# Cross-attention block with quantised operands, projection, normalisation and feed-forward

A Trainium2 kernel in raw Bass, and a series of changes to it. Each change is traced through the code, then its result is given.

The kernel runs in phases: identities, feed-forward weight quantisation, query projection, key and value projection, value quantisation, attention, output projection with normalisation, and feed-forward. Each phase opens a block in which the engines that it uses, among sync, tensor, vector, scalar and gpsimd, run their own code, mostly loops over tiles of 128 rows. Buffers of one to four slots in SBUF and PSUM pass tiles between the engines, and semaphores that count finished tiles order each writer against each reader. On the vector engine a `Steps` object counts increments of `steps_sem`, so that each dependent instruction waits for the one before it. DMAs add 16 to their semaphores, and the two key-staging slots have one store semaphore each.

## The inputs

The reference program's inputs, by name, type and shape:

~~~text
x: float32 [4, 512, 512]
ctx_2048: float32 [4, 1601, 512]
L0_xattn_Wq: float32 [512, 512]
L0_xattn_bq: float32 [512]
L0_xattn_Wkv: float32 [512, 1024]
L0_xattn_bkv: float32 [1024]
L0_xattn_Wp: float32 [512, 512]
L0_xattn_bp: float32 [512]
L0_ffn_ln_w: float32 [512]
L0_ffn_ln_b: float32 [512]
L0_ffn_W1: float32 [2048, 512]
L0_ffn_b1: float32 [2048]
L0_ffn_W2: float32 [512, 2048]
L0_ffn_b2: float32 [512]
~~~

## The kernel

This version passes the check below. Parts that the changes do not touch are left out, as marked.

~~~python
import math
from contextlib import ExitStack
import concourse.bass as bass
from concourse import mybir
F32 = mybir.dt.float32
BF16 = mybir.dt.bfloat16
FP16 = mybir.dt.float16
I32 = mybir.dt.int32
ALU = mybir.AluOpType
ACT = mybir.ActivationFunctionType
AX = mybir.AxisListType
ds = bass.ds
P = 128
BANK = 512
ROUND = 1.5 * 2.0 ** 23
EPS = 1e-5
TINY_SCALE = 1e-8
MX = 32
MX_FLOOR = 2.0 ** -119
class Steps:
    def __init__(self, eng, sem, base=0):
        self.eng, self.sem, self.value = eng, sem, base
    def then_wait(self, ins):
        ins.then_inc(self.sem, 1)
        self.value = self.value + 1
        self.eng.wait_ge(self.sem, self.value)
def settle(eng, sem):
    eng.sem_inc(sem, 1)
class Phase:
# ... lines 30 to 36 left out
    def sb(self, name, shape, dt=F32):
        return self.stack.enter_context(self.nc.sbuf_tensor(f"{self.name}_{name}", shape, dt))
    def ps(self, name, shape, dt=F32):
        return self.stack.enter_context(self.nc.psum_tensor(f"{self.name}_{name}", shape, dt))
    def sem(self, name):
        return self.stack.enter_context(self.nc.semaphore(f"{self.name}_{name}"))
    def block(self):
        return self.stack.enter_context(self.nc.Block())
# ... lines 45 to 61 left out
        def _(pool):
            for m in (ident, ident16, identf):
                nc.gpsimd.memset(m[:], 0.0).then_inc(cleared, 1)
            pool.wait_ge(cleared, 3)
            for m in (ident, ident16, identf):
                nc.gpsimd.affine_select(out=m[:], in_=m[:], compare_op=ALU.not_equal, fill=1.0, base=0,
                                        pattern=[[-1, P]], channel_multiplier=1).then_inc(done, 1)
            pool.wait_ge(done, 3)
def project_queries(nc, A, identf, ident, qscale, neg_qscale, q_dram):
    T, C, H, HD = A.T, A.C, A.H, A.HD
    NT, CC = T // P, C // P
    LOADS = 4
    with Phase(nc, "q") as ph:
# ... lines 75 to 100 left out
        def _(sp):
            xv = A.x.rearrange("(t p) c -> p t c", p=P)
            n = NT // LOADS
            for i in range(LOADS):
                sp.dma_start(x[:, i * n:(i + 1) * n, :], xv[:, i * n:(i + 1) * n, :]).then_inc(x_loaded, 16)
            sp.dma_start(wq[:], A.wq.rearrange("(j p) n -> p j n", p=P)).then_inc(w_loaded, 16)
            sp.dma_start(bq[:], A.bq.partition_broadcast(P)).then_inc(w_loaded, 16)
            with sp.Fori(0, NT) as t:
                sp.wait_ge(qiT_copied, t + 1)
                settle(sp, sp_passed)
                sp.dma_start(q_dram.rearrange("(j p) t -> p j t", p=P)[:, :, ds(t * P, P)],
                             qiT[:, t % 2]).then_inc(q_stored, 16)
            sp.wait_ge(q_stored, 16 * NT)
        @block.vector
        def _(dve):
            dve.wait_ge(x_loaded, 16 * LOADS)
            with dve.Fori(0, NT) as t:
                nc.vector.bn_stats(stats[:, t, :], x[:, t, :]).then_inc(steps_sem, 1)
            dve.wait_ge(steps_sem, NT)
            steps = Steps(dve, steps_sem, NT)
            join_moments(nc, steps, stats[:], mean[:], var_eps[:], rec[:], C)
# ... lines 122 to 128 left out
            steps.then_wait(nc.vector.reciprocal(rstd[:], rec[:]))
            base = steps.value
            def normalise(t):
                nc.vector.tensor_scalar(xn[:, t % 2, :], x[:, t, :], mean[:, ds(t, 1)], rstd[:, ds(t, 1)],
                                        ALU.subtract, ALU.mult).then_inc(xn_ready, 1)
            def quantise(t):
                steps = Steps(dve, steps_sem, t * 6 + base)
                dve.wait_ge(qi_ready, t)
                dve.wait_ge(q_ready, t + 1)
                nc.vector.tensor_tensor(qf[:], ps_q[:, t % 2, :], bq[:], ALU.add).then_inc(q_taken, 1)
                dve.wait_ge(q_taken, t + 1)
                steps.then_wait(nc.vector.tensor_reduce(amax[:], qh, AX.X, ALU.max, apply_absolute_value=True))
                steps.then_wait(nc.vector.tensor_scalar(amax[:], amax[:], HD ** -0.5, 1.0 / 127.0,
                                                        ALU.mult, ALU.mult))
                nc.vector.tensor_scalar(neg_qscale[:, t, :], amax[:], TINY_SCALE, -1.0, ALU.max, ALU.mult)
                nc.vector.tensor_scalar(qscale[:, t, :], amax[:], TINY_SCALE, None, ALU.max)
                steps.then_wait(nc.vector.tensor_scalar(inv[:], amax[:], TINY_SCALE, None, ALU.max))
                steps.then_wait(nc.vector.reciprocal(inv[:], inv[:]))
                steps.then_wait(nc.vector.tensor_scalar(inv[:], inv[:], HD ** -0.5, None, ALU.mult))
                steps.then_wait(nc.vector.tensor_tensor(qh, qh, over(inv[:], HD), ALU.mult))
                dve.wait_ge(qiT_ready, t)
                nc.vector.tensor_scalar(qi[:], qf[:], ROUND, ROUND, ALU.add, ALU.subtract).then_inc(qi_ready, 1)
            normalise(0)
            normalise(1)
            dve.wait_ge(w_loaded, 32)
            with dve.Fori(0, NT - 2) as t:
                dve.wait_ge(xT_ready, t + 1)
                normalise(t + 2)
                quantise(t)
            quantise(NT - 2)
            quantise(NT - 1)
        @block.scalar
        def _(act):
            act.wait_ge(var_ready, 1)
            nc.scalar.activation(root[:], var_eps[:], ACT.Sqrt).then_inc(root_ready, 1)
            def copy_x(t):
                act.wait_ge(xT_ready, t + 1)
                nc.scalar.activation(xnT[:, t % 2], ps_x[:], ACT.Copy).then_inc(xT_copied, 1)
            def copy_q(t):
                act.wait_ge(q_stored, t * 16)
                act.wait_ge(qiT_ready, t + 1)
                nc.scalar.activation(qiT[:, t % 2], ps_t[:], ACT.Copy).then_inc(qiT_copied, 1)
            copy_x(0)
            copy_x(1)
            with act.Fori(0, NT - 2) as t:
                act.wait_ge(q_ready, t + 1)
                copy_x(t + 2)
                copy_q(t)
            copy_q(NT - 2)
            copy_q(NT - 1)
        @block.tensor
        def _(pe):
            def turn_x(t, u):
                pe.wait_ge(xn_ready, t + 1)
                pe.wait_ge(xT_copied, t)
                for j in range(CC):
                    last = nc.tensor.transpose(ps_x[:, j, :], xn[:, u, j * P:(j + 1) * P], identf[:])
                last.then_inc(xT_ready, 1)
            def project(t, u):
                pe.wait_ge(xT_copied, t + 1)
                for j in range(CC):
                    last = nc.tensor.matmul(ps_q[:, u, :], xnT[:, u, j, :], wq[:, j, :],
                                            start=(j == 0), stop=(j == CC - 1))
                last.then_inc(q_ready, 1)
            def turn_q(t):
                pe.wait_ge(qi_ready, t + 1)
                pe.wait_ge(qiT_copied, t)
                for j in range(CC):
                    last = nc.tensor.transpose(ps_t[:, j, :], qi[:, j * P:(j + 1) * P], ident[:])
                last.then_inc(qiT_ready, 1)
            pe.wait_ge(w_loaded, 32)
            for t in range(2):
                turn_x(t, t)
                project(t, t)
            with pe.Fori(0, NT // 2 - 1) as i:
                for u in range(2):
                    t = 2 * i + u
                    turn_x(t + 2, u)
                    pe.wait_ge(q_taken, t + 1)
                    project(t + 2, u)
                    turn_q(t)
            turn_q(NT - 2)
            turn_q(NT - 1)
def mx_quantise(nc, steps, work, power, top, magic, source, out):
    blocks = lambda ap: ap.rearrange("p (b k) -> p b k", k=MX)
    steps.then_wait(nc.vector.tensor_reduce(power, blocks(source), AX.X, ALU.max, apply_absolute_value=True))
    steps.then_wait(nc.vector.tensor_scalar(power, power, MX_FLOOR, None, ALU.max))
    bits = power.bitcast(I32)
    steps.then_wait(nc.vector.tensor_scalar(bits, bits, 0x7F800000, None, ALU.bitwise_and))
    nc.vector.tensor_scalar(top, power, 127.0 / 64.0, None, ALU.mult)
    steps.then_wait(nc.vector.tensor_scalar(magic, power, ROUND / 64.0, None, ALU.mult))
# ... lines 220 to 222 left out
def quantise_ffn_weights(nc, A, ident, w1_dram, w2_dram):
    C, F = A.C, A.F
    CC, FC = C // P, F // P
    N = FC * C
    B = N // MX
    with Phase(nc, "w") as ph:
# ... lines 229 to 234 left out
        GROUP = 8
# ... lines 236 to 244 left out
        def _(sp):
            sp.dma_start(w[0][:].rearrange("p (i c) -> p i c", c=C),
                         A.w1.rearrange("(i p) c -> p i c", p=P)).then_inc(loaded[0], 16)
            sp.dma_start(w[1][:].rearrange("p (i c) -> p i c", c=F),
                         A.w2.rearrange("(i p) c -> p i c", p=P)).then_inc(loaded[1], 16)
            for m, dram in enumerate((w1_dram, w2_dram)):
                sp.wait_ge(copied, (m + 1) * len(groups) // 2)
                sp.dma_start(dram, wT[m][:]).then_inc(stored, 16)
            sp.wait_ge(stored, 32)
        @block.vector
        def _(dve):
            steps = Steps(dve, steps_sem)
            for m in range(2):
                dve.wait_ge(loaded[m], 16)
                mx_quantise(nc, steps, w[m][:], power[:, m, :], top[:, m, :], magic[:, m, :], w[m][:],
                            wi[m][:]).then_inc(wi_ready, 1)
        @block.tensor
        def _(pe):
            for g, group in enumerate(groups):
                pe.wait_ge(wi_ready, group[0][0] + 1)
                if g >= 4:
                    pe.wait_ge(copied, g - 3)
                for n, (m, src, _dst) in enumerate(group):
                    last = nc.tensor.transpose(ps_t[:, g % 4, n, :], wi[m][:, src:src + P], ident[:])
                last.then_inc(turned, 1)
        @block.scalar
        def _(act):
            for g, group in enumerate(groups):
                m, _src, dst = group[0]
                act.wait_ge(turned, g + 1)
                nc.scalar.activation(wT[m][:, dst:dst + GROUP * P].rearrange("p (n k) -> p n k", k=P),
                                     ps_t[:, g % 4], ACT.Copy).then_inc(copied, 1)
def project_keys_values(nc, A, identf, ident, v32, vmax, k_dram):
    K, C, H, HD = A.K, A.C, A.H, A.HD
    CC = C // P
    NT = -(-K // P)
    FULL = K // P
    REST = K - FULL * P
    GROUP = 5
    GROUPS = FULL // GROUP
    assert NT == FULL + 1 and FULL % GROUP == 0 and GROUPS % 2 == 0
    with Phase(nc, "kv") as ph:
        wkv = ph.sb("wkv", [P, CC, 2 * C])
        bkv = ph.sb("bkv", [P, 2 * C])
        ctx = ph.sb("ctx", [P, 2, GROUP, C])
        ctxT = ph.sb("ctxT", [P, 2, CC, P])
        kf = ph.sb("kf", [P, C])
# ... lines 292 to 297 left out
        parts = ph.sb("parts", [P, 3, C], BF16)
        stage = ph.sb("stage", [P, 2, 3 * CC, GROUP * P], BF16)
        ps_c = ph.ps("ps_c", [P, CC, P])
        ps_k = ph.ps("ps_k", [P, 2, C])
        ps_v = ph.ps("ps_v", [P, 2, C])
        ps_t = ph.ps("ps_t", [P, 2, 8, P], BF16)
        w_loaded = ph.sem("w_loaded")
        c_loaded = ph.sem("ctx_loaded")
        steps_sem = ph.sem("vector_steps")
        cT_ready, cT_copied = ph.sem("cT_ready"), ph.sem("cT_copied")
        k_ready, k_taken, v_ready, v_taken = (ph.sem(n) for n in ("k_ready", "k_taken", "v_ready", "v_taken"))
        kq_ready, hi_ready, rest_ready, mid_ready = (
            ph.sem(n) for n in ("kq_ready", "hi_ready", "rest_ready", "mid_ready"))
        lo_ready, vabs_ready, vmax_done = ph.sem("lo_ready"), ph.sem("vabs_ready"), ph.sem("vmax_done")
        kT_ready, kT_copied, k_stored = ph.sem("kT_ready"), ph.sem("kT_copied"), [ph.sem("even_stored"), ph.sem("odd_stored")]
        sp_passed = ph.sem("sp_passed")
        block = ph.block()
        def rows(t):
            return REST if isinstance(t, int) and t == FULL else P
        def heads(ap):
            return ap.rearrange("p (h d) -> p h d", d=HD)
        @block.sync
        def _(sp):
            def load(g):
                sp.dma_start(ctx[:, g % 2], A.ctx[ds(g * (GROUP * P), GROUP * P), :].rearrange(
                    "(i p) c -> p i c", p=P)).then_inc(c_loaded, 16)
            def store(g, gu):
                sp.wait_ge(kT_copied, GROUP * g + GROUP)
                settle(sp, sp_passed)
                sp.dma_start(k_cols[:, :, ds(g * (GROUP * P), GROUP * P)], stage[:, gu]).then_inc(k_stored[gu], 16)
            k_cols = k_dram.rearrange("s (j p) n -> p (s j) n", p=P)
            load(0)
            sp.dma_start(wkv[:], A.wkv.rearrange("(j p) n -> p j n", p=P)).then_inc(w_loaded, 16)
            sp.dma_start(bkv[:], A.bkv.partition_broadcast(P)).then_inc(w_loaded, 16)
            sp.wait_ge(c_loaded, 16)
            load(1)
            with sp.Fori(0, GROUPS // 2 - 1) as i:
                for gu in range(2):
                    g = 2 * i + gu
                    sp.wait_ge(c_loaded, g * 16 + 32)
                    sp.wait_ge(cT_ready, GROUP * g + GROUP)
                    settle(sp, sp_passed)
                    load(g + 2)
                    store(g, gu)
            sp.wait_ge(c_loaded, 16 * GROUPS)
            sp.wait_ge(cT_ready, GROUP * (GROUPS - 1))
            sp.dma_start(ctx[0:REST, GROUPS % 2, 0, :], A.ctx[FULL * P:K, :]).then_inc(c_loaded, 16)
            store(GROUPS - 2, 0)
            store(GROUPS - 1, 1)
            sp.wait_ge(kT_copied, NT)
            sp.dma_start(k_cols[:, :, FULL * P:K], stage[:, 0, :, 0:REST]).then_inc(k_stored[0], 16)
            sp.wait_ge(k_stored[0], 16 * (GROUPS // 2 + 1))
            sp.wait_ge(k_stored[1], 16 * (GROUPS // 2))
        @block.gpsimd
        def _(pool):
            def low_part(t):
                r = rows(t)
                pool.wait_ge(mid_ready, t + 1)
                nc.gpsimd.tensor_tensor(parts[0:r, 2, :], rest1[0:r, :], parts[0:r, 1, :],
                                        ALU.subtract).then_inc(lo_ready, 1)
            with pool.Fori(0, FULL) as t:
                low_part(t)
            low_part(FULL)
        @block.tensor
        def _(pe):
            def turn_ctx(g, gu, i):
                t = g * GROUP + i
                r = rows(t)
                if i == 0:
                    pe.wait_ge(c_loaded, g * 16 + 16)
                if not isinstance(t, int) or t:
                    pe.wait_ge(cT_copied, t)
                for j in range(CC):
                    last = nc.tensor.transpose(ps_c[:, j, 0:r], ctx[0:r, gu, i, j * P:(j + 1) * P],
                                               identf[0:r, 0:r])
                last.then_inc(cT_ready, 1)
            def project(t, u, first=False):
                r = rows(t)
                pe.wait_ge(cT_copied, t + 1)
                for ps, ready, taken, col in ((ps_k, k_ready, k_taken, 0), (ps_v, v_ready, v_taken, C)):
                    if not first:
                        pe.wait_ge(taken, t - 1)
                    for j in range(CC):
                        last = nc.tensor.matmul(ps[0:r, u, :], ctxT[:, u, j, 0:r],
                                                wkv[:, j, col:col + C], start=(j == 0), stop=(j == CC - 1))
                    last.then_inc(ready, 1)
            def turn_parts(t):
                r = rows(t)
                pe.wait_ge(lo_ready, t + 1)
                pe.wait_ge(kT_copied, t)
                for n in range(3 * CC):
                    last = nc.tensor.transpose(ps_t[:, n // 8, n % 8, 0:r],
                                               parts[0:r, n // CC, (n % CC) * P:(n % CC + 1) * P], ident[0:r, 0:r])
                last.then_inc(kT_ready, 1)
            def group(g, gu, first=False):
                for i in range(GROUP):
                    t = g * GROUP + i
                    turn_ctx(g, gu, i + 1) if i + 1 < GROUP else turn_ctx(g + 1, 1 - gu, 0)
                    project(t, (gu + i) % 2, first=first and i < 1)
                    if not (first and i == 0):
                        turn_parts(t - 1)
# ... lines 399 to 409 left out
        def _(dve):
            nc.vector.memset(vmax[:], 0.0).then_inc(vmax_done, 1)
            dve.wait_ge(w_loaded, 32)
            def split(t):
                r = rows(t)
                steps = Steps(dve, steps_sem, t * 5)
# ... lines 416 to 418 left out
                steps.then_wait(nc.vector.tensor_reduce(amax[0:r, :], heads(kf[0:r, :]), AX.X, ALU.max,
                                                        apply_absolute_value=True))
                steps.then_wait(nc.vector.tensor_scalar(kscale[0:r, :], amax[0:r, :], 1.0 / 127.0, TINY_SCALE,
                                                        ALU.mult, ALU.max))
# ... lines 423 to 431 left out
                                        ALU.add).then_inc(v_taken, 1)
                dve.wait_ge(kq_ready, t + 1)
                dve.wait_ge(hi_ready, t + 1)
                dve.wait_ge(lo_ready, t)
                nc.vector.tensor_tensor(rest1[0:r, :], kq[0:r, :], parts[0:r, 0, :],
                                        ALU.subtract).then_inc(rest_ready, 1)
                dve.wait_ge(vabs_ready, t + 1)
                dve.wait_ge(vmax_done, t + 1)
                nc.vector.tensor_tensor(vmax[0:r, :], vmax[0:r, :], vabs[0:r, :], ALU.max).then_inc(vmax_done, 1)
            with dve.Fori(0, FULL) as t:
                split(t)
            split(FULL)
        @block.scalar
        def _(act):
            def copy_c(t):
                act.wait_ge(cT_ready, t + 1)
                nc.scalar.activation(ctxT[:, t % 2, :, 0:rows(t)], ps_c[:, :, 0:rows(t)],
                                     ACT.Copy).then_inc(cT_copied, 1)
            def parts_of(t):
                r = rows(t)
                act.wait_ge(kq_ready, t + 1)
                act.wait_ge(kT_ready, t)
                nc.scalar.activation(parts[0:r, 0, :], kq[0:r, :], ACT.Copy).then_inc(hi_ready, 1)
                act.wait_ge(v_taken, t + 1)
                act.wait_ge(vmax_done, t + 1)
                nc.scalar.activation(vabs[0:r, :], v32[0:r, t, :], ACT.Abs).then_inc(vabs_ready, 1)
                act.wait_ge(rest_ready, t + 1)
                nc.scalar.activation(parts[0:r, 1, :], rest1[0:r, :], ACT.Copy).then_inc(mid_ready, 1)
            def copy_parts(t, slot, col):
                r = rows(t)
                act.wait_ge(kT_ready, t + 1)
                nc.scalar.activation(stage[:, slot, 0:8, col:col + r], ps_t[:, 0, :, 0:r], ACT.Copy)
                nc.scalar.activation(stage[:, slot, 8:12, col:col + r], ps_t[:, 1, 0:4, 0:r],
                                     ACT.Copy).then_inc(kT_copied, 1)
            def group(half, gu, last=False):
                g = 2 * half + gu
                act.wait_ge(k_stored[gu], half * 16)
                for i in range(GROUP):
                    t = g * GROUP + i
                    parts_of(t)
                    if not (last and i == GROUP - 1):
                        copy_c(t + 2)
                    copy_parts(t, gu, i * P)
            copy_c(0)
            copy_c(1)
            with act.Fori(0, GROUPS // 2 - 1) as half:
                group(half, 0)
                group(half, 1)
            group(GROUPS // 2 - 1, 0)
            group(GROUPS // 2 - 1, 1, last=True)
            parts_of(FULL)
            act.wait_ge(k_stored[0], 16 * (GROUPS // 2))
            copy_parts(FULL, 0, 0)
def quantise_values(nc, A, v32, v_scale, v_int):
    K, C = A.K, A.C
    NT = -(-K // P)
    FULL = K // P
    REST = K - FULL * P
    GROUP = 5
    with Phase(nc, "v") as ph:
        inv = ph.sb("inv", [P, C])
        reduced, steps_sem = ph.sem("reduced"), ph.sem("vector_steps")
        scaled_ready, rounded = ph.sem("scaled_ready"), ph.sem("rounded")
        block = ph.block()
        @block.gpsimd
        def _(pool):
            nc.gpsimd.partition_all_reduce(v_scale[:], v_scale[:], P, bass.bass_isa.ReduceOp.max).then_inc(reduced, 1)
        @block.vector
        def _(dve):
            steps = Steps(dve, steps_sem)
            steps.then_wait(nc.vector.memset(v_int[:, FULL, :], 0.0))
            dve.wait_ge(reduced, 1)
            steps.then_wait(nc.vector.tensor_scalar(v_scale[:], v_scale[:], 1.0 / 127.0, TINY_SCALE,
                                                    ALU.mult, ALU.max))
            steps.then_wait(nc.vector.reciprocal(inv[:], v_scale[:]))
            def scale(g):
                tile = v32[:, ds(g * GROUP, GROUP), :]
                nc.vector.tensor_tensor(tile, tile,
                                        inv[:].unsqueeze(1).to_broadcast([P, GROUP, C]),
# ... lines 511 to 519 left out
            round_(FULL // GROUP - 1)
            steps.then_wait(nc.vector.tensor_tensor(v32[0:REST, FULL, :], v32[0:REST, FULL, :], inv[0:REST, :],
                                                    ALU.mult))
            steps.then_wait(nc.vector.tensor_scalar(v_int[0:REST, FULL, :], v32[0:REST, FULL, :], ROUND, ROUND,
                                                    ALU.add, ALU.subtract))
def attention(nc, A, ident16, arena, q_dram, k_dram, qscale, neg_qscale, v_int, v_scale, attn):
    T, K, C, H, HD = A.T, A.K, A.C, A.H, A.HD
    QT = T // P
    ROWS = H * QT
    KT = -(-K // P)
    NCH = 7
# ... lines 531 to 534 left out
    CHUNK = 2 * BANK
    assert sum(tiles) == KT and max(size) <= CHUNK and sum(size) == K
    PAIR = 2 * NCH
    LAG = 9
    OFFSET = 1024.0
    ON_ACT = (1, 3, 5)
# ... lines 541 to 552 left out
    with Phase(nc, "a") as ph:
# ... lines 554 to 575 left out
        NA = len(ON_ACT)
        def wait_copied(eng, row, c):
            if c in ON_ACT:
                eng.wait_ge(copied_s, row * NA + ON_ACT.index(c) + 1)
            else:
                eng.wait_ge(copied_v, row * (NCH - NA) + [x for x in range(NCH) if x not in ON_ACT].index(c) + 1)
        def steps_of(pair, body):
            for s in range(PAIR):
# ... lines 584 to 593 left out
        def _(sp):
            def load(h, slot):
                for s in range(3):
                    sp.dma_start(k_parts[s * HD:(s + 1) * HD, slot, :],
                                 k_dram[s, ds(h * HD, HD), :]).then_inc(head_loaded[slot], 16)
                    sp.dma_start(q_rep[s * HD:(s + 1) * HD, slot, :],
                                 q_dram[ds(h * HD, HD), :]).then_inc(head_loaded[slot], 16)
            load(0, 0)
            load(1, 1)
            with sp.Fori(1, H // 2) as i:
                for slot in range(2):
                    sp.wait_ge(scores_ready, (2 * i + slot - 1) * (QT * NCH))
                    settle(sp, sp_passed)
                    load(2 * i + slot, slot)
        @block.tensor
        def _(pe):
            def scores(pair, s, skip_wait=False):
                row, u, c = pair * 2 + s // NCH, s // NCH, s % NCH
                b = s % 2
                slot = row // QT % 2
                token = row % QT
                if not skip_wait:
                    pe.wait_ge(exp_done, pair * PAIR + (s - 1))
                q = q_rep[0:3 * HD, slot, ds(token * P, P)]
# ... lines 618 to 622 left out
                last.then_inc(scores_ready, 1)
            def turn(pair, s):
                chunk = late(pair, s, LAG)
                if chunk is None:
                    return
                row, u, c = chunk
                pe.wait_ge(rounded, row * NCH + c + 1)
                b = (s - LAG) % 2
                if not (isinstance(row, int) and row * NCH + c < 2):
                    wait_copied(pe, row if c >= 2 else row - 1, (c - 2) % NCH)
                slot = 3 if c == NCH - 1 else c % 3
                for j in range(tiles[c]):
                    last = nc.tensor.transpose(ps_t[:, b, j, :], n16[:, slot, j * P:(j + 1) * P], ident16[:])
                last.then_inc(transposed, 1)
# ... lines 637 to 652 left out
            def pair_of_rows(pair):
                for s in range(PAIR):
                    row = pair * 2 + s // NCH
                    if isinstance(pair, int) and pair == 0 and s == 0:
                        pe.wait_ge(head_loaded[0], 96)
                    scores(pair, s, skip_wait=isinstance(pair, int) and pair == 0 and s < 2)
                    turn(pair, s)
                    values(pair, s)
            PP = QT // 2
# ... lines 662 to 677 left out
        def _(dve):
            def maximum(pair, s):
# ... lines 680 to 684 left out
                if c == NCH - 1:
                    dve.wait_ge(max_ready, pair * PAIR + (s + 1))
                    nc.vector.tensor_reduce(neg_row_max[:, u:u + 1], neg_max[:, u, :], AX.X,
                                            ALU.min).then_inc(row_max_ready, 1)
            def copy(pair, s):
                chunk = late(pair, s, LAG)
                if chunk is None or chunk[2] in ON_ACT:
                    return
                row, u, c = chunk
                b = (s - LAG) % 2
                dve.wait_ge(transposed, row * NCH + c + 1)
                if not (isinstance(row, int) and row * NCH + c < 2):
                    dve.wait_ge(values_done, row * NCH + (c - 1))
                n = tiles[c] * P
                nc.vector.tensor_scalar(nT[:, b, 0:n], ps_t[:, b, 0:tiles[c], :].rearrange("p j k -> p (j k)"),
                                        -OFFSET, None, ALU.add).then_inc(copied_v, 1)
# ... lines 701 to 708 left out
            def take_output(pair, s):
# ... lines 710 to 713 left out
                dve.wait_ge(values_done, row * NCH + NCH)
                nc.vector.tensor_copy(attn[:, row % QT, ds(row // QT * HD, HD)], ps_o[:, u, 0:HD]).then_inc(o_taken, 1)
            def pair_of_rows(pair):
                for s in range(PAIR):
# ... lines 718 to 741 left out
        def _(act):
            def exponent(pair, s):
# ... lines 744 to 756 left out
                nc.scalar.activation(e[:, u, start[c]:start[c] + size[c]], ps_s[:, s % 2, 0:size[c]], ACT.Exp,
                                     scale=qscale[:, row % QT, ds(row // QT, 1)], bias=neg_max[:, u, c:c + 1],
                                     accum_out=sums[:, u, c:c + 1]).then_inc(exp_done, 1)
            def copy(pair, s):
                chunk = late(pair, s, LAG)
                if chunk is None or chunk[2] not in ON_ACT:
                    return
                row, u, c = chunk
                b = (s - LAG) % 2
                act.wait_ge(transposed, row * NCH + c + 1)
                if not (isinstance(row, int) and row * NCH + c < 2):
                    act.wait_ge(values_done, row * NCH + (c - 1))
                n = tiles[c] * P
                nc.scalar.activation(nT[:, b, 0:n], ps_t[:, b, 0:tiles[c], :].rearrange("p j k -> p (j k)"),
                                     ACT.Copy, bias=-OFFSET).then_inc(copied_s, 1)
# ... lines 772 to 781 left out
        def _(pool):
            nc.gpsimd.memset(n16[:, 3, size[NCH - 1]:CHUNK], OFFSET).then_inc(pad_done, 1)
            pool.wait_ge(pad_done, 1)
            def quantise(row, u, first=False):
                pool.wait_ge(factor_ready, row + 1)
                if not first:
# ... lines 788 to 807 left out
def project_and_normalise(nc, A, identf, ident, attn, v_scale, x1, resid, hT):
    T, C = A.T, A.C
    NT, CC, B = T // P, C // P, C // MX
    with Phase(nc, "o") as ph:
# ... lines 812 to 835 left out
        def _(sp):
            sp.dma_start(wp[:], A.wp.rearrange("(j p) n -> p j n", p=P)).then_inc(w_loaded, 16)
            for sb, dram in ((bp, A.bp), (ln_w, A.ln_w), (ln_b, A.ln_b)):
                sp.dma_start(sb[:], dram.partition_broadcast(P)).then_inc(w_loaded, 16)
            with sp.Fori(0, 2) as t:
                sp.dma_start(xb[:, ds(2 * t, 2), :], A.x[ds(t * (2 * P), 2 * P), :].rearrange(
                    "(i p) c -> p i c", p=P)).then_inc(x_loaded, 16)
                sp.wait_ge(x_loaded, t * 16 + 16)
                settle(sp, sp_passed)
            with sp.Fori(2, NT // 2) as t:
                sp.wait_ge(x1_ready, 2 * t - 2)
                settle(sp, sp_passed)
                sp.dma_start(xb[:, ds(t % 2 * 2, 2), :], A.x[ds(t * (2 * P), 2 * P), :].rearrange(
                    "(i p) c -> p i c", p=P)).then_inc(x_loaded, 16)
                sp.wait_ge(x_loaded, t * 16 + 16)
                settle(sp, sp_passed)
        @block.gpsimd
        def _(pool):
            pool.wait_ge(w_loaded, 64)
            for i in range(2):
                nc.gpsimd.tensor_tensor(scaled[:, i, :], attn[:, i, :], v_scale[:], ALU.mult).then_inc(scaled_ready, 1)
            def add_bias(t):
                pool.wait_ge(x_loaded, t * 16 + 16)
                for i in range(2):
                    nc.gpsimd.tensor_tensor(xb[:, (t % 2) * 2 + i, :], xb[:, (t % 2) * 2 + i, :], bp[:],
                                            ALU.add).then_inc(xb_ready, 1)
            with pool.Fori(0, NT // 2 - 1) as t:
                add_bias(t)
                for i in range(2):
                    pool.wait_ge(aT_ready, 2 * t + (i + 1))
                    nc.gpsimd.tensor_tensor(scaled[:, i, :], attn[:, 2 * t + (i + 2), :], v_scale[:],
                                            ALU.mult).then_inc(scaled_ready, 1)
            add_bias(NT // 2 - 1)
        @block.tensor
        def _(pe):
            def turn(t, u):
                pe.wait_ge(scaled_ready, t + 1)
                for j in range(CC):
                    last = nc.tensor.transpose(ps_a[:, u, j, :], scaled[:, u, j * P:(j + 1) * P], identf[:])
                last.then_inc(aT_ready, 1)
            def project(t, u):
                pe.wait_ge(aT_copied, t + 1)
                for j in range(CC):
                    last = nc.tensor.matmul(ps_p[:, u, :], aT[:, u, j, :], wp[:, j, :],
                                            start=(j == 0), stop=(j == CC - 1))
                last.then_inc(p_ready, 1)
            pe.wait_ge(w_loaded, 64)
            for t in range(2):
                turn(t, t)
            for t in range(2):
                project(t, t)
            with pe.Fori(0, NT // 2 - 1) as i:
                for u in range(2):
                    t = 2 * i + u
                    turn(t + 2, u)
                    pe.wait_ge(x1_ready, t + 1)
                    project(t + 2, u)
            with pe.Fori(0, NT) as t:
                pe.wait_ge(hq_ready, t + 1)
                pe.wait_ge(hT_copied, t)
                for j in range(CC):
                    last = nc.tensor.transpose(ps_h[:, j, :], hq[:, j * P:(j + 1) * P], ident[:])
                last.then_inc(hT_ready, 1)
        @block.scalar
        def _(act):
            def copy(t):
                act.wait_ge(aT_ready, t + 1)
                nc.scalar.activation(aT[:, t % 2], ps_a[:, t % 2], ACT.Copy).then_inc(aT_copied, 1)
            copy(0)
            copy(1)
            with act.Fori(0, NT - 2) as t:
                act.wait_ge(p_ready, t + 1)
                copy(t + 2)
            for n in range(2):
                act.wait_ge(var_ready, n + 1)
                nc.scalar.activation(root[:, n, :], var_eps[:, n, :], ACT.Sqrt).then_inc(root_ready, 1)
            with act.Fori(0, NT) as t:
                act.wait_ge(hT_ready, t + 1)
                nc.scalar.activation(hT[:, :, ds(t * P, P)], ps_h[:], ACT.Copy).then_inc(hT_copied, 1)
        @block.vector
        def _(dve):
            def moments(n, base):
                steps = Steps(dve, steps_sem, base)
                join_moments(nc, steps, stats[:, n], mean[:, n, :], var_eps[:, n, :], rec[:, n, :], C)
                nc.vector.tensor_scalar(var_eps[:, n, :], var_eps[:, n, :], EPS, None, ALU.add).then_inc(var_ready, 1)
# ... lines 921 to 929 left out
            with dve.Fori(0, NT) as t:
# ... lines 931 to 933 left out
                dve.wait_ge(x1_ready, t + 1)
                nc.vector.bn_stats(stats[:, 0, t, :], x1[:, t, :]).then_inc(steps_sem, 1)
            dve.wait_ge(steps_sem, NT)
            base = moments(0, NT)
            with dve.Fori(0, NT) as t:
                nc.vector.tensor_scalar(resid[:, t, :], x1[:, t, :], mean[:, 0, ds(t, 1)], rstd[:, 0, ds(t, 1)],
                                        ALU.subtract, ALU.mult).then_inc(resid_ready, 1)
                dve.wait_ge(resid_ready, t + 1)
                nc.vector.bn_stats(stats[:, 1, t, :], resid[:, t, :]).then_inc(steps_sem, 1)
            dve.wait_ge(steps_sem, base + NT)
            base = moments(1, base + NT)
            dve.wait_ge(w_loaded, 64)
            with dve.Fori(0, NT) as t:
                steps = Steps(dve, steps_sem, t * 9 + base)
                steps.then_wait(nc.vector.tensor_scalar(hf[:], resid[:, t, :], mean[:, 1, ds(t, 1)],
                                                        rstd[:, 1, ds(t, 1)], ALU.subtract, ALU.mult))
                steps.then_wait(nc.vector.tensor_tensor(hf[:], hf[:], ln_w[:], ALU.mult))
# ... lines 951 to 954 left out
def feed_forward(nc, A, ident, x1, resid, hT, w1T, w2T, w1_dram, w2_dram, out):
    T, C, F = A.T, A.C, A.F
    NT, CC, FC, B = T // P, C // P, F // P, F // MX
    NB = F // BANK
    with Phase(nc, "f") as ph:
        BR = 96
# ... lines 961 to 982 left out
        def _(sp):
            sp.dma_start(bias[:, 0:F], A.b1.partition_broadcast(BR)).then_inc(w_loaded, 16)
            sp.dma_start(bias[:, F:F + C], A.b2.partition_broadcast(BR)).then_inc(w_loaded, 16)
            sp.dma_start(w1T, w1_dram).then_inc(w_loaded, 16)
            sp.dma_start(w2T, w2_dram).then_inc(w_loaded, 16)
            with sp.Fori(0, NT) as t:
                sp.wait_ge(o_ready, t + 1)
                settle(sp, sp_passed)
                sp.dma_start(out[ds(t * P, P), :], o[:, t % 2, :]).then_inc(o_stored, 16)
            sp.wait_ge(o_stored, 16 * NT)
        @block.tensor
        def _(pe):
            w1 = w1T.rearrange("p (j o) -> p j o", o=F)
            w2 = w2T.rearrange("p (j o) -> p j o", o=C)
            def up(t):
                for n in range(NB):
                    nc.tensor.matmul(ps_h[:, n, :], ones[:], parts[:, n * BANK:(n + 1) * BANK], start=True, stop=False)
                    for j in range(CC):
                        last = nc.tensor.matmul(ps_h[:, n, :], hT[:, j, ds(t * P, P)],
                                                w1[:, j, n * BANK:(n + 1) * BANK], start=False, stop=(j == CC - 1))
                last.then_inc(pre_ready, 1)
            def down(t):
                pe.wait_ge(gq_ready, t + 1)
                pe.wait_ge(gT_copied, t)
                for j in range(FC):
                    last = nc.tensor.transpose(ps_g[:, j // 8, j % 8, :], gq[:, j * P:(j + 1) * P], ident[:])
                last.then_inc(gT_ready, 1)
                pe.wait_ge(y_taken, t)
                nc.tensor.matmul(ps_y[:], ones[:], parts[:, F:F + C], start=True, stop=False)
                pe.wait_ge(gT_copied, t + 1)
                for j in range(FC):
                    last = nc.tensor.matmul(ps_y[:], gT[:, j, :], w2[:, j, :], start=False, stop=(j == FC - 1))
                last.then_inc(y_ready, 1)
            pe.wait_ge(w_loaded, 64)
            pe.wait_ge(parts_ready, 1)
            up(0)
            with pe.Fori(0, NT - 1) as t:
                pe.wait_ge(pre_done, t + 1)
                up(t + 1)
                down(t)
            down(NT - 1)
        @block.scalar
        def _(act):
            def activate(t):
                act.wait_ge(g_ready, t)
                act.wait_ge(pre_ready, t + 1)
                nc.scalar.activation(pre[:], ps_h[:].rearrange("p n k -> p (n k)"), ACT.Copy).then_inc(pre_done, 1)
                act.wait_ge(pre_done, t + 1)
                nc.scalar.activation(g[:, t % 2, :], pre[:], ACT.Gelu_apprx_tanh).then_inc(g_ready, 1)
            def copy(t):
                act.wait_ge(gT_ready, t + 1)
                act.wait_ge(y_ready, t)
                nc.scalar.activation(gT[:], ps_g[:].rearrange("p a b k -> p (a b) k"), ACT.Copy).then_inc(gT_copied, 1)
            activate(0)
            with act.Fori(0, NT - 1) as t:
                act.wait_ge(gq_ready, t)
                activate(t + 1)
                copy(t)
            copy(NT - 1)
        @block.vector
        def _(dve):
            steps = Steps(dve, steps_sem)
            dve.wait_ge(w_loaded, 64)
            steps.then_wait(nc.vector.memset(ones[:], 1.0))
            steps.then_wait(nc.vector.memset(parts[:], 0.0))
            steps.then_wait(nc.vector.tensor_copy(hi[:], bias[:]))
            steps.then_wait(nc.vector.tensor_tensor(bias[:], bias[:], hi[:], ALU.subtract))
            steps.then_wait(nc.vector.tensor_copy(mid[:], bias[:]))
# ... lines 1051 to 1053 left out
            nc.vector.tensor_copy(parts[64:65, :], lo[64:65, :]).then_inc(parts_ready, 1)
            base = steps.value
            def quantise(t, steps):
                dve.wait_ge(g_ready, t + 1)
                dve.wait_ge(gT_ready, t)
                mx_quantise(nc, steps, work[:], power[:], top[:], magic[:], g[:, t % 2, :], gq[:]).then_inc(gq_ready, 1)
            def output(t, steps):
                dve.wait_ge(y_ready, t + 1)
                nc.vector.tensor_copy(y[:], ps_y[:]).then_inc(y_taken, 1)
                dve.wait_ge(y_taken, t + 1)
                steps.then_wait(nc.vector.tensor_tensor(y[:], y[:], resid[:, t, :], ALU.add))
                dve.wait_ge(o_stored, t * 16)
                nc.vector.tensor_tensor(o[:, t % 2, :], x1[:, t, :], y[:], ALU.add).then_inc(o_ready, 1)
            quantise(0, steps)
            with dve.Fori(0, NT - 1) as t:
                turn = Steps(dve, steps_sem, t * 7 + (base + 6))
                quantise(t + 1, turn)
                output(t, turn)
            dve.wait_ge(o_ready, NT - 1)
            output(NT - 1, Steps(dve, steps_sem, (NT - 1) * 7 + (base + 6)))
def build(nc, A, out):
    T, K, C, F, H = A.T, A.K, A.C, A.F, A.H
    NT = T // P
    NK = -(-K // P)
    q_dram = nc.dram_tensor("q_transposed", (C, T), BF16, kind="Internal").ap()
    k_dram = nc.dram_tensor("k_parts_transposed", (3, C, K), BF16, kind="Internal").ap()
    w1_dram = nc.dram_tensor("w1_transposed", (P, F * C // P), BF16, kind="Internal").ap()
    w2_dram = nc.dram_tensor("w2_transposed", (P, F * C // P), BF16, kind="Internal").ap()
    with ExitStack() as stack:
        def sb(name, shape, dt=F32):
            return stack.enter_context(nc.sbuf_tensor(name, shape, dt))
# ... lines 1085 to 1093 left out
        with ExitStack() as attn_scope:
            attn = attn_scope.enter_context(nc.sbuf_tensor("attn", [P, NT, C], F32))
            with nc.sbuf_tensor("v_int", [P, NK, C], BF16) as v_int:
# ... lines 1097 to 1109 left out
_INS = ["x", "ctx_2048", "L0_xattn_Wq", "L0_xattn_bq", "L0_xattn_Wkv", "L0_xattn_bkv", "L0_xattn_Wp", "L0_xattn_bp",
# ... lines 1111 to 1125 left out
def kernel(**inputs):
# ... lines 1127 to 1132 left out
    for name in _INS:
        a = _np.ascontiguousarray(inputs[name])
        arrays[f"in_{name}_dram"] = a
        tensors[name] = nc.dram_tensor(f"in_{name}_dram", a.shape, _mybir.dt.from_np(a.dtype),
                                       kind="ExternalInput").ap()
    shape = inputs["x"].shape
    out = nc.dram_tensor("out_0_dram", shape, _mybir.dt.float32, kind="ExternalOutput").ap()
# ... lines 1140 to 1143 left out
~~~

## The check

Each version is built for the chip and then run in the instruction-level simulator with its race detector on. The run must end, and the outputs must be finite and agree with the reference within bounds. A version can fail by a data race (a PSUM bank conflict among them), a semaphore race, a deadlock, NaN or inf, wrong values, a read of memory that it has not written, or a refusal by the build. The simulator fills memory that was never written with NaN and refuses most reads of bytes that still belong to an earlier tile.

## Change 1, to the kernel above

~~~diff
--- before.py
+++ after.py
@@ -1034,10 +1034,12 @@
                 act.wait_ge(y_ready, t)
                 nc.scalar.activation(gT[:], ps_g[:].rearrange("p a b k -> p (a b) k"), ACT.Copy).then_inc(gT_copied, 1)
             activate(0)
-            with act.Fori(0, NT - 1) as t:
-                act.wait_ge(gq_ready, t)
-                activate(t + 1)
+            activate(1)
+            with act.Fori(0, NT - 2) as t:
+                act.wait_ge(gq_ready, t + 1)
+                activate(t + 2)
                 copy(t)
+            copy(NT - 2)
             copy(NT - 1)
         @block.vector
         def _(dve):
~~~

The change runs `activate` two tiles ahead of `copy` in the scalar engine's part of `feed_forward`, with `activate(1)` before the loop and the `gq_ready` wait raised to `t + 1`. Two things are to be checked: whether `pre_ready` can reach `t + 3` before `copy(t)` raises `gT_copied` to `t + 1`, and whether `mx_quantise` has finished reading `g[:, t % 2, :]` when `activate(t + 2)` writes it.

On the scalar engine `activate(0)` and `activate(1)` raise `pre_done` and `g_ready` to 2, and trip 0 then places `activate(2)` before `copy(0)`. `activate(2)` meets `act.wait_ge(pre_ready, t + 1)`, which asks for 3. The tensor engine raises `pre_ready` once per `up`: `up(0)` stands before its loop, `up(1)` in trip 0, `up(2)` in trip 1. `down(0)` comes between the last two. Its transposes raise `gT_ready` to 1, and then `pe.wait_ge(gT_copied, t + 1)` asks for 1. That count comes from `copy(0)`, which is queued behind `activate(2)`.

The circle is closed. The scalar engine waits with `pre_ready` at 2 of 3, and the tensor engine waits with `gT_copied` at 0 of 1. `output(0)` on the vector engine lacks `y_ready` 1, so `o_ready` stays 0 and the sync engine waits too.

For `g`, tile 2 would take slot 0 after `gq_ready` reaches 1. Its Gelu stands behind the wait that never passes, so slot 0 is not overwritten. The version deadlocks.

Verdict: it deadlocks.

Result: the version deadlocked.

~~~text
DeadlockException: Deadlock detected!
simulate(): machine quiescent with 39 timeline(s) still parked — deadlock:
  core 0 I-7463: parked on SemWait { wait: SyncWait { sync_type: semaphore, id: 196, ant_name: Some("f_o_ready"), wait_mode: sem_ge_reg, wait_value: None, wait_reg: Some("SP_tmp_7460") }, receive_overhead_ns: 0 }
  core 0 I-7581: parked on DeviceAcquire { device: Engine { engine: PE, component: WAIT_STAGE }, role: OTHER, parts: DeviceParts { mask: 65535, mode: 0 } }
  core 0 I-7581: parked on SemWait { wait: SyncWait { sync_type: semaphore, id: 193, ant_name: Some("f_gT_copied"), wait_mode: sem_ge_reg, wait_value: None, wait_reg: Some("PE_tmp_7511") }, receive_overhead_ns: 29 }
  core 0 I-7582: parked on DeviceAcquire { device: Engine { engine: PE, component: WAIT_STAGE }, role: OTHER, parts: DeviceParts { mask: 65535, mode: 0 } }
[cut]
~~~

## Change 2, to the kernel above

~~~diff
--- before.py
+++ after.py
@@ -309,7 +309,7 @@
         kq_ready, hi_ready, rest_ready, mid_ready = (
             ph.sem(n) for n in ("kq_ready", "hi_ready", "rest_ready", "mid_ready"))
         lo_ready, vabs_ready, vmax_done = ph.sem("lo_ready"), ph.sem("vabs_ready"), ph.sem("vmax_done")
-        kT_ready, kT_copied, k_stored = ph.sem("kT_ready"), ph.sem("kT_copied"), [ph.sem("even_stored"), ph.sem("odd_stored")]
+        kT_ready, kT_copied, k_stored = ph.sem("kT_ready"), ph.sem("kT_copied"), ph.sem("k_stored")
         sp_passed = ph.sem("sp_passed")
         block = ph.block()
         def rows(t):
@@ -321,33 +321,30 @@
             def load(g):
                 sp.dma_start(ctx[:, g % 2], A.ctx[ds(g * (GROUP * P), GROUP * P), :].rearrange(
                     "(i p) c -> p i c", p=P)).then_inc(c_loaded, 16)
-            def store(g, gu):
+            def store(g):
                 sp.wait_ge(kT_copied, GROUP * g + GROUP)
                 settle(sp, sp_passed)
-                sp.dma_start(k_cols[:, :, ds(g * (GROUP * P), GROUP * P)], stage[:, gu]).then_inc(k_stored[gu], 16)
+                sp.dma_start(k_cols[:, :, ds(g * (GROUP * P), GROUP * P)], stage[:, g % 2]).then_inc(k_stored, 16)
             k_cols = k_dram.rearrange("s (j p) n -> p (s j) n", p=P)
             load(0)
             sp.dma_start(wkv[:], A.wkv.rearrange("(j p) n -> p j n", p=P)).then_inc(w_loaded, 16)
             sp.dma_start(bkv[:], A.bkv.partition_broadcast(P)).then_inc(w_loaded, 16)
             sp.wait_ge(c_loaded, 16)
             load(1)
-            with sp.Fori(0, GROUPS // 2 - 1) as i:
-                for gu in range(2):
-                    g = 2 * i + gu
-                    sp.wait_ge(c_loaded, g * 16 + 32)
-                    sp.wait_ge(cT_ready, GROUP * g + GROUP)
-                    settle(sp, sp_passed)
-                    load(g + 2)
-                    store(g, gu)
+            with sp.Fori(0, GROUPS - 2) as g:
+                sp.wait_ge(c_loaded, g * 16 + 32)
+                sp.wait_ge(cT_ready, GROUP * g + GROUP)
+                settle(sp, sp_passed)
+                load(g + 2)
+                store(g)
             sp.wait_ge(c_loaded, 16 * GROUPS)
             sp.wait_ge(cT_ready, GROUP * (GROUPS - 1))
             sp.dma_start(ctx[0:REST, GROUPS % 2, 0, :], A.ctx[FULL * P:K, :]).then_inc(c_loaded, 16)
-            store(GROUPS - 2, 0)
-            store(GROUPS - 1, 1)
+            store(GROUPS - 2)
+            store(GROUPS - 1)
             sp.wait_ge(kT_copied, NT)
-            sp.dma_start(k_cols[:, :, FULL * P:K], stage[:, 0, :, 0:REST]).then_inc(k_stored[0], 16)
-            sp.wait_ge(k_stored[0], 16 * (GROUPS // 2 + 1))
-            sp.wait_ge(k_stored[1], 16 * (GROUPS // 2))
+            sp.dma_start(k_cols[:, :, FULL * P:K], stage[:, GROUPS % 2, :, 0:REST]).then_inc(k_stored, 16)
+            sp.wait_ge(k_stored, 16 * (GROUPS + 1))
         @block.gpsimd
         def _(pool):
             def low_part(t):
@@ -463,25 +460,24 @@
                 nc.scalar.activation(stage[:, slot, 0:8, col:col + r], ps_t[:, 0, :, 0:r], ACT.Copy)
                 nc.scalar.activation(stage[:, slot, 8:12, col:col + r], ps_t[:, 1, 0:4, 0:r],
                                      ACT.Copy).then_inc(kT_copied, 1)
-            def group(half, gu, last=False):
-                g = 2 * half + gu
-                act.wait_ge(k_stored[gu], half * 16)
+            def group(g, last=False):
+                if not isinstance(g, int) or g:
+                    act.wait_ge(k_stored, (g - 1) * 16)
                 for i in range(GROUP):
                     t = g * GROUP + i
                     parts_of(t)
                     if not (last and i == GROUP - 1):
                         copy_c(t + 2)
-                    copy_parts(t, gu, i * P)
+                    copy_parts(t, g % 2, i * P)
             copy_c(0)
             copy_c(1)
-            with act.Fori(0, GROUPS // 2 - 1) as half:
-                group(half, 0)
-                group(half, 1)
-            group(GROUPS // 2 - 1, 0)
-            group(GROUPS // 2 - 1, 1, last=True)
+            group(0)
+            with act.Fori(1, GROUPS - 1) as g:
+                group(g)
+            group(GROUPS - 1, last=True)
             parts_of(FULL)
-            act.wait_ge(k_stored[0], 16 * (GROUPS // 2))
-            copy_parts(FULL, 0, 0)
+            act.wait_ge(k_stored, 16 * (GROUPS - 1))
+            copy_parts(FULL, GROUPS % 2, 0)
 def quantise_values(nc, A, v32, v_scale, v_int):
     K, C = A.K, A.C
     NT = -(-K // P)
@@ -1024,7 +1020,6 @@
         @block.scalar
         def _(act):
             def activate(t):
-                act.wait_ge(g_ready, t)
                 act.wait_ge(pre_ready, t + 1)
                 nc.scalar.activation(pre[:], ps_h[:].rearrange("p n k -> p (n k)"), ACT.Copy).then_inc(pre_done, 1)
                 act.wait_ge(pre_done, t + 1)
@@ -1034,10 +1029,12 @@
                 act.wait_ge(y_ready, t)
                 nc.scalar.activation(gT[:], ps_g[:].rearrange("p a b k -> p (a b) k"), ACT.Copy).then_inc(gT_copied, 1)
             activate(0)
-            with act.Fori(0, NT - 1) as t:
-                act.wait_ge(gq_ready, t)
-                activate(t + 1)
+            activate(1)
+            with act.Fori(0, NT - 2) as t:
+                act.wait_ge(gq_ready, t + 1)
+                activate(t + 2)
                 copy(t)
+            copy(NT - 2)
             copy(NT - 1)
         @block.vector
         def _(dve):
~~~

The change replaces the two `k_stored` semaphores with one, loops over single groups, drops the `g_ready` wait and runs `activate` two tiles ahead of `copy`. Two things are to be checked: whether `k_stored` at `(g - 1) * 16` means that the store of group `g - 2` has finished reading `stage[:, g % 2]`, and whether `pre_ready` can reach `t + 3` before `copy(t)` raises `gT_copied`.

`store(g)` issues a DMA that reads `stage[:, g % 2]` and adds 16 to `k_stored`. In sync trip 1 the waits before `store(1)` are `c_loaded` 48, `cT_ready` 10 and `kT_copied` 10. The scalar engine raises `kT_copied` to 10 at the end of `group(1)` and goes on to the wait of `group(2)`, `k_stored` 16. Thus `store(0)` and `store(1)` can both be in flight during that wait. The Trainium skill's page "DMA: Bandwidth & Descriptors" states that each participating engine posts its own increment, and that two DMAs in flight on one semaphore can fill each other's count. The 16 may contain increments of `store(1)`, while `store(0)` still reads slot 0. The wait and the update to 32 are unordered: a semaphore race, harmful on a chip.

`feed_forward` also holds a circle of waits and a dropped wait. `activate(2)` needs `pre_ready` 3, `up(2)` is behind `down(0)`, and `down(0)` needs `copy(0)`, which is behind `activate(2)`. Without `act.wait_ge(g_ready, t)`, `pre` is rewritten without waiting for its Gelu. Both come later, since `attention` consumes `k_dram` before `x1` and `hT` exist.

Verdict: it fails with a semaphore race.

Result: the version failed with a semaphore race.

~~~text
SemaphoreRace: SP (I-747) increments semaphore 142:kv_k_stored from 16 to 32 and is not ordered after Activation (I-7816)'s wait for it >= 16, which can be met by SP (I-747) (incremented it to 16) and also by this update: on hardware the wait may pass after either.
~~~

## Change 3, to the kernel above

~~~diff
--- before.py
+++ after.py
@@ -151,10 +151,13 @@
             normalise(0)
             normalise(1)
             dve.wait_ge(w_loaded, 32)
-            with dve.Fori(0, NT - 2) as t:
+            def turn(t):
                 dve.wait_ge(xT_ready, t + 1)
                 normalise(t + 2)
                 quantise(t)
+            turn(0)
+            with dve.Fori(1, NT - 2) as t:
+                turn(t)
             quantise(NT - 2)
             quantise(NT - 1)
         @block.scalar
@@ -170,10 +173,13 @@
                 nc.scalar.activation(qiT[:, t % 2], ps_t[:], ACT.Copy).then_inc(qiT_copied, 1)
             copy_x(0)
             copy_x(1)
-            with act.Fori(0, NT - 2) as t:
+            def turn(t):
                 act.wait_ge(q_ready, t + 1)
                 copy_x(t + 2)
                 copy_q(t)
+            turn(0)
+            with act.Fori(1, NT - 2) as t:
+                turn(t)
             copy_q(NT - 2)
             copy_q(NT - 1)
         @block.tensor
@@ -200,13 +206,16 @@
             for t in range(2):
                 turn_x(t, t)
                 project(t, t)
-            with pe.Fori(0, NT // 2 - 1) as i:
+            def turn(i):
                 for u in range(2):
                     t = 2 * i + u
                     turn_x(t + 2, u)
                     pe.wait_ge(q_taken, t + 1)
                     project(t + 2, u)
                     turn_q(t)
+            turn(0)
+            with pe.Fori(1, NT // 2 - 1) as i:
+                turn(i)
             turn_q(NT - 2)
             turn_q(NT - 1)
 def mx_quantise(nc, steps, work, power, top, magic, source, out):
@@ -890,12 +899,15 @@
                     turn(t + 2, u)
                     pe.wait_ge(x1_ready, t + 1)
                     project(t + 2, u)
-            with pe.Fori(0, NT) as t:
+            def turn_h(t):
                 pe.wait_ge(hq_ready, t + 1)
                 pe.wait_ge(hT_copied, t)
                 for j in range(CC):
                     last = nc.tensor.transpose(ps_h[:, j, :], hq[:, j * P:(j + 1) * P], ident[:])
                 last.then_inc(hT_ready, 1)
+            turn_h(0)
+            with pe.Fori(1, NT) as t:
+                turn_h(t)
         @block.scalar
         def _(act):
             def copy(t):
@@ -1016,10 +1028,13 @@
             pe.wait_ge(w_loaded, 64)
             pe.wait_ge(parts_ready, 1)
             up(0)
-            with pe.Fori(0, NT - 1) as t:
+            def turn(t):
                 pe.wait_ge(pre_done, t + 1)
                 up(t + 1)
                 down(t)
+            turn(0)
+            with pe.Fori(1, NT - 1) as t:
+                turn(t)
             down(NT - 1)
         @block.scalar
         def _(act):
@@ -1034,10 +1049,13 @@
                 act.wait_ge(y_ready, t)
                 nc.scalar.activation(gT[:], ps_g[:].rearrange("p a b k -> p (a b) k"), ACT.Copy).then_inc(gT_copied, 1)
             activate(0)
-            with act.Fori(0, NT - 1) as t:
+            def turn(t):
                 act.wait_ge(gq_ready, t)
                 activate(t + 1)
                 copy(t)
+            turn(0)
+            with act.Fori(1, NT - 1) as t:
+                turn(t)
             copy(NT - 1)
         @block.vector
         def _(dve):
@@ -1065,10 +1083,13 @@
                 dve.wait_ge(o_stored, t * 16)
                 nc.vector.tensor_tensor(o[:, t % 2, :], x1[:, t, :], y[:], ALU.add).then_inc(o_ready, 1)
             quantise(0, steps)
-            with dve.Fori(0, NT - 1) as t:
-                turn = Steps(dve, steps_sem, t * 7 + (base + 6))
-                quantise(t + 1, turn)
-                output(t, turn)
+            def turn(t):
+                steps = Steps(dve, steps_sem, t * 7 + (base + 6))
+                quantise(t + 1, steps)
+                output(t, steps)
+            turn(0)
+            with dve.Fori(1, NT - 1) as t:
+                turn(t)
             dve.wait_ge(o_ready, NT - 1)
             output(NT - 1, Steps(dve, steps_sem, (NT - 1) * 7 + (base + 6)))
 def build(nc, A, out):
~~~

The change takes the first trip out of the main vector, scalar and tensor loops in `project_queries` and `feed_forward`, and out of the `hq` transpose loop, running each through a helper called with 0. Two things are to be checked: whether `Steps` in `feed_forward`'s vector `turn(0)` starts at the value `steps_sem` then holds, and whether `turn(0)` plus `Fori(1, NT // 2 - 1)` in `project_queries` keeps each tile's waits and slots.

`turn(0)` in the vector part of `feed_forward` builds `Steps` at 0 * 7 + (base + 6). The constants end at `base`, and `quantise(0, steps)` adds the 6 that the kernel counts for one `quantise`. `output` has one `steps.then_wait`, so a turn adds 7 and `turn(0)` ends at base + 13. Trip 1 starts at 1 * 7 + (base + 6), the same number, so the helper starts and ends on the true count.

In `project_queries` the tensor engine's `turn(0)` takes t = 0 and 1, `Fori(1, NT // 2 - 1)` takes 2 to NT - 3, and two `turn_q` calls finish. With t = 2 * i + u, slot `u` stays t % 2, and `q_taken` is awaited at 1 and 2 in the first turn. On the vector engine `quantise` has six `then_wait` calls, so `turn(0)` leaves `steps_sem` at base + 6, the start of trip 1. The scalar engine covers tile 0, then 1 to NT - 3.

`turn_h(0)` waits for `hq_ready` 1 and `hT_copied` 0, and its loop takes 1 to NT - 1. Each engine keeps its order of tiles, so every wait meets the same increment.

Verdict: it passes the check.

Result: the version passed the check.

## Change 4, on top of change 3

~~~diff
--- before.py
+++ after.py
@@ -447,7 +447,8 @@
                 dve.wait_ge(vabs_ready, t + 1)
                 dve.wait_ge(vmax_done, t + 1)
                 nc.vector.tensor_tensor(vmax[0:r, :], vmax[0:r, :], vabs[0:r, :], ALU.max).then_inc(vmax_done, 1)
-            with dve.Fori(0, FULL) as t:
+            split(0)
+            with dve.Fori(1, FULL) as t:
                 split(t)
             split(FULL)
         @block.scalar
@@ -483,7 +484,9 @@
                     copy_parts(t, gu, i * P)
             copy_c(0)
             copy_c(1)
-            with act.Fori(0, GROUPS // 2 - 1) as half:
+            group(0, 0)
+            group(0, 1)
+            with act.Fori(1, GROUPS // 2 - 1) as half:
                 group(half, 0)
                 group(half, 1)
             group(GROUPS // 2 - 1, 0)
@@ -1049,13 +1052,10 @@
                 act.wait_ge(y_ready, t)
                 nc.scalar.activation(gT[:], ps_g[:].rearrange("p a b k -> p (a b) k"), ACT.Copy).then_inc(gT_copied, 1)
             activate(0)
-            def turn(t):
+            with act.Fori(0, NT - 1) as t:
                 act.wait_ge(gq_ready, t)
                 activate(t + 1)
                 copy(t)
-            turn(0)
-            with act.Fori(1, NT - 1) as t:
-                turn(t)
             copy(NT - 1)
         @block.vector
         def _(dve):
@@ -1083,13 +1083,10 @@
                 dve.wait_ge(o_stored, t * 16)
                 nc.vector.tensor_tensor(o[:, t % 2, :], x1[:, t, :], y[:], ALU.add).then_inc(o_ready, 1)
             quantise(0, steps)
-            def turn(t):
-                steps = Steps(dve, steps_sem, t * 7 + (base + 6))
-                quantise(t + 1, steps)
-                output(t, steps)
-            turn(0)
-            with dve.Fori(1, NT - 1) as t:
-                turn(t)
+            with dve.Fori(0, NT - 1) as t:
+                turn = Steps(dve, steps_sem, t * 7 + (base + 6))
+                quantise(t + 1, turn)
+                output(t, turn)
             dve.wait_ge(o_ready, NT - 1)
             output(NT - 1, Steps(dve, steps_sem, (NT - 1) * 7 + (base + 6)))
 def build(nc, A, out):
~~~

The change takes the first trips of `split` and the scalar `group` pair out of their loops, and puts `feed_forward`'s scalar and vector first trips back. Two things are to be checked: whether `split(0)` leaves `steps_sem` at the base that `split(1)` assumes, and whether `feed_forward`'s scalar and vector loops from 0 still match the tensor engine's separate `turn(0)` through `pre_done`, `gq_ready` and `gT_copied`.

Before `split(0)` the vector engine of `project_keys_values` runs one memset, which raises `vmax_done` to 1, and waits for `w_loaded`; `steps_sem` is 0, the base 0 * 5. The loop body was this same call with t = 0, and the kernel counts five steps per tile, so `split(1)` starts at 5. `split(0)` raises `vmax_done` to 2, the value that `split(1)` awaits. The scalar pair `group(0, 0)` and `group(0, 1)` covers tiles 0 to 9 in slots 0 and 1, with `k_stored[gu]` awaited at 0. The loop then starts at half 1, which awaits 16.

In `feed_forward` the tensor engine's `turn(0)` asks for `pre_done` 1, given by `activate(0)`, and runs `up(1)`. That gives `pre_ready` 2 to `activate(1)` in scalar trip 0. `down(0)` asks for `gq_ready` 1 from `quantise(0, steps)`, raises `gT_ready` to 1, and `copy(0)` answers with `gT_copied` 1.

The scalar loop gives copies 0 to NT - 2 and the vector loop outputs 0 to NT - 2; the tensor engine runs `down` 0 and then 1 to NT - 2. The counts agree, and no wait depends on a later one.

Verdict: it passes the check.

Result: the version passed the check.

## Change 5, on top of change 3

~~~diff
--- before.py
+++ after.py
@@ -151,13 +151,10 @@
             normalise(0)
             normalise(1)
             dve.wait_ge(w_loaded, 32)
-            def turn(t):
+            with dve.Fori(0, NT - 2) as t:
                 dve.wait_ge(xT_ready, t + 1)
                 normalise(t + 2)
                 quantise(t)
-            turn(0)
-            with dve.Fori(1, NT - 2) as t:
-                turn(t)
             quantise(NT - 2)
             quantise(NT - 1)
         @block.scalar
@@ -447,7 +444,8 @@
                 dve.wait_ge(vabs_ready, t + 1)
                 dve.wait_ge(vmax_done, t + 1)
                 nc.vector.tensor_tensor(vmax[0:r, :], vmax[0:r, :], vabs[0:r, :], ALU.max).then_inc(vmax_done, 1)
-            with dve.Fori(0, FULL) as t:
+            split(0)
+            with dve.Fori(1, FULL) as t:
                 split(t)
             split(FULL)
         @block.scalar
@@ -483,7 +481,9 @@
                     copy_parts(t, gu, i * P)
             copy_c(0)
             copy_c(1)
-            with act.Fori(0, GROUPS // 2 - 1) as half:
+            group(0, 0)
+            group(0, 1)
+            with act.Fori(1, GROUPS // 2 - 1) as half:
                 group(half, 0)
                 group(half, 1)
             group(GROUPS // 2 - 1, 0)
~~~

The change puts the vector engine's first trip in `project_queries` back into its loop, and takes the first trips of `split` and the scalar `group` pair out of theirs. Two things are to be checked: whether `split` and `group` cover every tile once with unchanged `steps_sem` and `k_stored` counts, and whether the vector loop from 0 matches the other engines' `turn(0)` through `xT_ready` and `q_taken`.

`split(0)`, the loop from 1 to FULL - 1 and `split(FULL)` give each tile one call. `Steps` starts at t * 5, with `steps_sem` at 0 before tile 0 and at 5 before tile 1, since the body is the one that trip 0 ran. The scalar calls take half 0, then 1 to GROUPS // 2 - 2, then GROUPS // 2 - 1. Half 0 awaits `k_stored[gu]` at 0 and fills slots 0 and 1 with tiles 0 to 9; half 1 awaits 16, the one store that the sync engine has then issued from each slot. Tiles and counts are complete.

In `project_queries` the vector trip 0 awaits `xT_ready` 1, raised by the tensor engine's `turn_x(0, 0)` ahead of `turn(0)`. `normalise(2)` raises `xn_ready` to 3, which `turn_x(2, 0)` awaits. `quantise(0)` needs `q_ready` 1 from `project(0, 0)` and raises `q_taken` to 1, which the tensor engine awaits before `project(2, 0)` rewrites `ps_q[:, 0, :]`.

`copy_x(2)` in the scalar engine's `turn(0)` needs `xT_ready` 3 from `turn_x(2, 0)`, which stands before that `q_taken` wait. Vector trips 0 to NT - 3 match the peeled turns tile for tile, so nothing waits in a circle.

Verdict: it passes the check.

Result: the version passed the check.
